# A change to a kernel

A Trainium2 kernel in raw Bass for eight cores. Each change is traced through the code before it is run; then its result is given, and at the end why.

## The inputs

From the reference program:

~~~python
kernel_name = 'mk_seq_preln_d1_jaxref_1024_a85ac7'
def setup_inputs(seed: int = 0):
    np.random.seed(seed)
    _w = jnp.asarray
    def _L0_attn_setup():
        import jax, jax.numpy as jnp
        import numpy as np
        N_HEAD = 16
        key = jax.random.key(seed)
        ks = jax.random.split(key, 5)
        B, T, C = (4, 1024, 1024)
        d = C // N_HEAD
        x = jax.random.normal(ks[0], (B, T, C), dtype=jnp.float32)
        w_attn = jax.random.normal(ks[1], (C, 3 * C), dtype=jnp.float32) * 0.02
        w_proj = jax.random.normal(ks[2], (C, C), dtype=jnp.float32) * 0.02
        embk = 0.02 * jax.random.normal(ks[3], (T, d), dtype=jnp.float32)
        embv = 0.02 * jax.random.normal(ks[4], (T, d), dtype=jnp.float32)
        return {'x': x, 'w_attn': w_attn, 'w_proj': w_proj, 'embk': embk, 'embv': embv}
    _L0_attn_in = _L0_attn_setup()
    def _L0_ffn_setup():
        import jax, jax.numpy as jnp
        import numpy as np
        B, S, D, H, E = (4, 2048, 1024, 2048, 8)
        key = jax.random.key(seed)
        ks = jax.random.split(key, 8)
        scale = 0.02
        return {'x': jax.random.normal(ks[0], (B, S, D), dtype=jnp.float32), 'Wr': jax.random.normal(ks[1], (D, E), dtype=jnp.float32) * scale, 'br': jnp.zeros((E,), dtype=jnp.float32), 'W1': jax.random.normal(ks[2], (E, D, H), dtype=jnp.float32) * scale, 'b1': jnp.zeros((E, H), dtype=jnp.float32), 'W2': jax.random.normal(ks[3], (E, H, D), dtype=jnp.float32) * scale, 'b2': jnp.zeros((E, D), dtype=jnp.float32)}
    _L0_ffn_in = _L0_ffn_setup()
    _d = {
        "L0_attn_x": _L0_attn_in["x"],
        "L0_attn_w_attn": _L0_attn_in["w_attn"],
        "L0_attn_w_proj": _L0_attn_in["w_proj"],
        "L0_attn_embk": _L0_attn_in["embk"],
        "L0_attn_embv": _L0_attn_in["embv"],
        "L0_ffn_Wr": _L0_ffn_in["Wr"],
        "L0_ffn_br": _L0_ffn_in["br"],
        "L0_ffn_W1": _L0_ffn_in["W1"],
        "L0_ffn_b1": _L0_ffn_in["b1"],
        "L0_ffn_W2": _L0_ffn_in["W2"],
        "L0_ffn_b2": _L0_ffn_in["b2"],
    }
    _x0 = _d["L0_attn_x"]
    _d["L0_attn_x"] = jax.random.normal(jax.random.fold_in(jax.random.key(seed), 1), (8, 2048, 1024), dtype=_x0.dtype)
    del _x0
    return _d
~~~

## The kernel

This version passes the check below. Parts that the changes do not touch are left out, as marked.

~~~python
import numpy as np
import ml_dtypes
import concourse.bass as bass
import concourse.mybir as mybir
from concourse.bass_utils import run_bass_kernel_spmd
from concourse.bass import AP
from contextlib import ExitStack
F32 = mybir.dt.float32
U32 = mybir.dt.uint32
I32 = mybir.dt.int32
BF16 = mybir.dt.bfloat16
AF = mybir.ActivationFunctionType
ALU = mybir.AluOpType
AXX = mybir.AxisListType.X
T = 2048
C = 1024
NT = 16
HD = 2048
NE = 8
NEGBIG = -1.0e30
NV = 256
NU = 128
ND = 1024
NK = 1152
WR = 1280
PAD = 384
NSLOT = 8
R_AHEAD = 9
Y_LAG = 8
REL = 2
NB = 15
NA = 8
XW = 1040
OUT = 1 << 20
NCONST = 14 * 16
NCROW = 8 + 7 + 64 + NB
WP = 4
FP = 16
class Ring:
    def __init__(self, size):
        self.at = {}
        self.uses = [0] * size
        self.n = 0
    def take(self, key):
        k = self.n % len(self.uses)
        self.n += 1
        self.at[key] = (k, self.uses[k])
        self.uses[k] += 1
def first_key(i):
    return max(0, (i - 8) * 128)
def chunks(n):
    return [(c, min(c + 512, n)) for c in range(0, n, 512)]
def projection_order():
    order = [("xtr", t, 0) for t in range(4)]
    for g in range(4):
        groups = [("q", g, p) for p in range(8)] + [("k", g, p) for p in range(8)] + [("v", g, s) for s in range(8)]
        for n, group in enumerate(groups):
            order.append(group)
            if g < 3 and n in (3, 8, 13, 18):
                order.append(("xtr", 4 * g + 4 + (n - 3) // 5, 0))
    return order
def distances(i):
    return min(i + 1, 8) * 128
def attention_order():
    order = [("r", v, c) for v in range(R_AHEAD) for c in range(len(chunks(distances(v // 16))))]
# ... lines 66 to 112 left out
def build():
    nc = bass.Bass("TRN2", target_bir_lowering=False)
    x_in = nc.dram_tensor("x", [T, C], F32, kind="ExternalInput").ap()
    w_attn = nc.dram_tensor("w_attn", [C, 3 * C], F32, kind="ExternalInput").ap()
    w_proj = nc.dram_tensor("w_proj", [C, C], F32, kind="ExternalInput").ap()
    ekr_in = nc.dram_tensor("ekr", [64, ND], F32, kind="ExternalInput").ap()
    evr_in = nc.dram_tensor("evr", [ND, 64], F32, kind="ExternalInput").ap()
    wr_in = nc.dram_tensor("wr", [128, 64], F32, kind="ExternalInput").ap()
    br_in = nc.dram_tensor("br", [1, NE], F32, kind="ExternalInput").ap()
    w1_in = nc.dram_tensor("w1", [NE * 128, 8 * HD], F32, kind="ExternalInput").ap()
    b1_in = nc.dram_tensor("b1", [NE * 128, 16], F32, kind="ExternalInput").ap()
    w2_in = nc.dram_tensor("w2", [NE * 128, 16 * C], F32, kind="ExternalInput").ap()
    b2_in = nc.dram_tensor("b2", [NE, C], F32, kind="ExternalInput").ap()
    eye_bf = nc.dram_tensor("eye_bf", [128, 128], BF16, kind="ExternalInput").ap()
    crow_in = nc.dram_tensor("crow", [1, NCROW], F32, kind="ExternalInput").ap()
    pcol_in = nc.dram_tensor("pcol", [128, 2], F32, kind="ExternalInput").ap()
    tokid_in = nc.dram_tensor("tokid", [128, NT], I32, kind="ExternalInput").ap()
    upper_in = nc.dram_tensor("upper", [128, 128], BF16, kind="ExternalInput").ap()
    y_out = nc.dram_tensor("y", [T, C], F32, kind="ExternalOutput").ap()
    xs_w = nc.dram_tensor("xs", [NB * 256, XW // 2], I32, kind="Internal").ap()
    xs = xs_w.bitcast(BF16)
    btab = nc.dram_tensor("btab", [40, C], BF16, kind="Internal").ap()
    x_spill = nc.dram_tensor("x_spill", [T, C], F32, kind="Internal").ap()
    rs = nc.dram_tensor("rs", [NSLOT * 2 * 128, WR], BF16, kind="Internal").ap()
    bm = nc.dram_tensor("bm", [NSLOT * 2 * 128, WR], BF16, kind="Internal").ap()
# ... lines 138 to 146 left out
        elif kind in ("q", "v", "r"):
            rbanks.take((kind, a, b))
        elif kind == "xtr":
            tbanks.take((kind, a))
        elif kind == "t":
            tbanks.take((kind, a))
            grp_no[a] = len(grp_no)
        elif kind in ("yt", "xt"):
            tbanks.take((kind, a))
        elif kind == "proj":
            for dc in range(2):
                banks.take((kind, a, dc))
        elif kind == "lg":
            banks.take((kind, a))
    bank_of = {key: (k, use) for key, (k, use) in banks.at.items()}
    bank_of.update({key: (2 + k, use) for key, (k, use) in rbanks.at.items()})
    with ExitStack() as gctx:
        E = gctx.enter_context
        def sem(name):
            return E(nc.semaphore(name))
        eye_sb = E(nc.sbuf_tensor("eye_sb", [128, 128], BF16))
        upper_sb = E(nc.sbuf_tensor("upper_sb", [128, 128], BF16))
        onesm_sb = E(nc.sbuf_tensor("onesm_sb", [128, 128], BF16))
        crow_sb = E(nc.sbuf_tensor("crow_sb", [128, NCROW], F32))
        pcol_sb = E(nc.sbuf_tensor("pcol_sb", [128, 2], F32))
        tokid_sb = E(nc.sbuf_tensor("tokid_sb", [128, NT], I32))
        br_sb = E(nc.sbuf_tensor("br_sb", [128, NE], F32))
        wr_sb = E(nc.sbuf_tensor("wr_sb", [128, 64], BF16))
        b1a_sb = E(nc.sbuf_tensor("b1a_sb", [128, NE * 16], F32))
        ekr_sb = E(nc.sbuf_tensor("ekr_sb", [128, ND], BF16))
        evf_sb = E(nc.sbuf_tensor("evf_sb", [128, 64], F32))
        st_sb = E(nc.sbuf_tensor("st_sb", [128, 64], F32))
        cst_sb = E(nc.sbuf_tensor("cst_sb", [128, 8], F32))
        mx_sb = E(nc.sbuf_tensor("mx_sb", [128, 2 * 16], F32))
        sum_sb = E(nc.sbuf_tensor("sum_sb", [128, 2 * 16], F32))
        ysc_sb = E(nc.sbuf_tensor("ysc_sb", [128, 2 * 16], F32))
        lg_sb = E(nc.sbuf_tensor("lg_sb", [128, 128], F32))
        xt_sb = E(nc.sbuf_tensor("xt_sb", [128, 2 * C], F32))
        s_const = sem("s_const")
        s_ms = sem("s_ms")
        s_fill = sem("s_fill")
        s_neg = sem("s_neg")
        s_zero = sem("s_zero")
        s_xsz = sem("s_xsz")
        s_x = [sem(f"s_x{k}") for k in range(2)]
        s_st = sem("s_st")
        s_rs = sem("s_rs")
        s_xn = sem("s_xn")
        s_wq = [sem(f"s_wq{k}") for k in range(3)]
        s_full = [sem(f"s_full{k}") for k in range(4)]
        s_free = [sem(f"s_free{k}") for k in range(4)]
        s_tfull = [sem(f"s_tfull{k}") for k in range(2)]
        s_tfree = [sem(f"s_tfree{k}") for k in range(2)]
        s_rw = [sem(f"s_rw{k}") for k in range(4)]
        s_rd = [sem(f"s_rd{k}") for k in range(3)]
        s_tab = sem("s_tab")
        s_exp = sem("s_exp")
        s_pw = [sem(f"s_pw{k}") for k in range(4)]
        s_bt = [sem(f"s_bt{k}") for k in range(3)]
        s_av = sem("s_av")
        s_ysd = sem("s_ysd")
        s_ys = sem("s_ys")
        s_wp = sem("s_wp")
        s_xq = [sem(f"s_xq{k}") for k in range(2)]
        s_spill = [sem(f"s_spill{k}") for k in range(2)]
        s_xn2 = sem("s_xn2")
        s_btab = sem("s_btab")
        s_bst = sem("s_bst")
        s_bld = sem("s_bld")
        s_rt = sem("s_rt")
        s_rexp = sem("s_rexp")
        s_rank = sem("s_rank")
        s_scat = sem("s_scat")
        s_wf = [sem(f"s_wf{k}") for k in range(4)]
        s_w1 = [sem(f"s_w1{k}") for k in range(2)]
        s_w2 = [sem(f"s_w2{k}") for k in range(2)]
        s_b1 = sem("s_b1")
        s_xr = [sem(f"s_xr{k}") for k in range(3)]
        s_xt = sem("s_xt")
        s_xb = sem("s_xb")
        s_meta = sem("s_meta")
        s_xg = [sem(f"s_xg{k}") for k in range(3)]
        s_h = sem("s_h")
        s_relu = sem("s_relu")
        s_o = sem("s_o")
        s_ev = sem("s_ev")
        s_y = [sem(f"s_y{k}") for k in range(3)]
        with ExitStack() as actx:
            A = actx.enter_context
            q_sb = A(nc.sbuf_tensor("q_sb", [128, NT * XW], BF16))
            pt_sb = A(nc.sbuf_tensor("pt_sb", [128, 3 * 1024], BF16))
            neg_sb = A(nc.sbuf_tensor("neg_sb", [128, 128], BF16))
            evr_sb = A(nc.sbuf_tensor("evr_sb", [128, 8 * 64], BF16))
            gap_sb = A(nc.sbuf_tensor("gap_sb", [128, 128], BF16))
            k_sb = A(nc.sbuf_tensor("k_sb", [128, 8 * T], BF16))
            v_sb = A(nc.sbuf_tensor("v_sb", [128, 16 * C], BF16))
            with ExitStack() as p1:
                B = p1.enter_context
                xnT = B(nc.sbuf_tensor("xnT", [128, 2 * 8 * 512], BF16))
                wqkv_sb = B(nc.sbuf_tensor("wqkv_sb", [128, 8 * 3072], BF16))
                xn_sb = B(nc.sbuf_tensor("xn_sb", [128, 2 * C], BF16))
                zero_sb = B(nc.sbuf_tensor("zero_sb", [128, WR // 2], BF16))
                fill_sb = B(nc.sbuf_tensor("fill_sb", [128, XW], BF16))
                btab_sb = B(nc.sbuf_tensor("btab_sb", [40, C], BF16))
                bt32_sb = B(nc.sbuf_tensor("bt32_sb", [40, C], F32))
            rel_sb = A(nc.sbuf_tensor("rel_sb", [128, 6 * (PAD + NK)], BF16))
            prv_sb = A(nc.sbuf_tensor("prv_sb", [128, 4 * ND], BF16))
            s_sb = A(nc.sbuf_tensor("s_sb", [128, 2 * T], F32))
            p_sb = A(nc.sbuf_tensor("p_sb", [128, 2 * 2 * T], BF16))
            bt_sb = A(nc.sbuf_tensor("bt_sb", [128, 6 * ND], BF16))
            wproj_sb = A(nc.sbuf_tensor("wproj_sb", [128, 8 * C], BF16))
            y_sb = A(nc.sbuf_tensor("y_sb", [128, C], BF16))
            yT_sb = A(nc.sbuf_tensor("yT_sb", [128, C], BF16))
            ps_s = [A(nc.psum_tensor(f"ps_s{k}", [128, 512], F32)) for k in range(4)]
            ps_t = [A(nc.psum_tensor(f"ps_t{k}", [128, 1024], BF16)) for k in range(2)]
            ps_y = [A(nc.psum_tensor(f"ps_y{k}", [128, 512], F32)) for k in range(2)]
        with ExitStack() as fctx:
            A = fctx.enter_context
            hT_sb = A(nc.sbuf_tensor("hT_sb", [128, 2 * 4096], BF16))
            xg_sb = A(nc.sbuf_tensor("xg_sb", [128, 3 * 2 * C], F32))
            w_sb = A(nc.sbuf_tensor("w_sb", [128, 2 * 32768], BF16))
            ohx_sb = A(nc.sbuf_tensor("ohx_sb", [40, NB * 128], BF16))
            bias_sb = A(nc.sbuf_tensor("bias_sb", [40, C], BF16))
            b1_sb = A(nc.sbuf_tensor("b1_sb", [128, NB * 16], F32))
            xb_sb = A(nc.sbuf_tensor("xb_sb", [128, 2 * C], BF16))
            xr_sb = A(nc.sbuf_tensor("xr_sb", [128, 3 * 2 * C], BF16))
            meta_sb = A(nc.sbuf_tensor("meta_sb", [128, NB * 4], I32))
            dp_sb = A(nc.sbuf_tensor("dp_sb", [128, 256], F32))
            oh_sb = A(nc.sbuf_tensor("oh_sb", [128, 128], BF16))
            r16_sb = A(nc.sbuf_tensor("r16_sb", [128, 5 * 16], F32))
            r8_sb = A(nc.sbuf_tensor("r8_sb", [128, 4 * 8], F32))
            cmp_sb = A(nc.sbuf_tensor("cmp_sb", [128, 8 * 23], F32))
            eb_sb = A(nc.sbuf_tensor("eb_sb", [128, 3 * NB], F32))
            pos_sb = A(nc.sbuf_tensor("pos_sb", [128, NT], U32))
            widx_sb = A(nc.sbuf_tensor("widx_sb", [128, NB], U32))
        steps = [n // 2 if n % 2 == 0 else NB - 1 - n // 2 for n in range(NB)]
        last_group = max(grp_no, key=grp_no.get)
        N_MS = 10
        N_NEG = NSLOT * 2 * 16
        q_f = q_sb[:].bitcast(F32).tensor
        q_i = q_sb[:].bitcast(I32).tensor
        def xt(i):
            return xt_sb[:, (i % 2) * C:(i % 2 + 1) * C]
        def xn(i):
            return xn_sb[:, (i % 2) * C:(i % 2 + 1) * C]
        ekr32 = v_sb[:, 0:2 * ND].bitcast(F32)
        evr32 = v_sb[:, 2 * ND:2 * ND + 1024].bitcast(F32)
        def xn2(i):
            return q_sb[:, i * XW:i * XW + C]
        def qT(v):
            i, h = divmod(v, 16)
            return q_sb[64 * (h % 2):64 * (h % 2) + 64, i * XW + h // 2 * 128:i * XW + (h // 2 + 1) * 128]
        def kT(v, a, b):
            h = v % 16
            return k_sb[64 * (h % 2):64 * (h % 2) + 64, h // 2 * T + a:h // 2 * T + b]
        def rel(v, a, b):
            o = v % 6 * (PAD + NK) + PAD
            return rel_sb[:, o + a:o + b]
        def prv(v, a, b):
            o = v % 4 * ND
            return prv_sb[:, o + a:o + b]
        def pw(v, a, b):
            o = v % 4 * T
            return p_sb[:, o + a:o + b]
        def group(key):
            v, g = key
            i = v // 16
            if g == REL:
                return bt_sb[:, v % 6 * ND:v % 6 * ND + distances(i)]
            return pw(v, g * 1024, min((g + 1) * 1024, (i + 1) * 128))
        def sums(v):
            o = v // 16 % 2 * 16 + v % 16
            return sum_sb[:, o:o + 1]
        def neg_max(v, n):
            o = v % 4 * 8 + n
            return mx_sb[:, o:o + 1]
        def key_chunks(v):
            return chunks((v // 16 + 1) * 128)
        def count(u, ring, by=16):
            return by * (u // ring + 1)
        def w1(q, k0, k1):
            return w_sb[:, q * 32768 + k0 * HD:q * 32768 + k1 * HD]
        def w2(q, m0, m1):
            return w_sb[:, q * 32768 + 16384 + m0 * C:q * 32768 + 16384 + m1 * C]
        def xb(n):
            return xb_sb[:]
        def xr(n):
            return xr_sb[:, (n % 3) * 2 * C:(n % 3 + 1) * 2 * C]
        def xbank(n, half):
            return ps_s[(10 * n + half) % 4][:].bitcast(BF16)
        def hbank(n, m):
            return ps_s[(10 * n + 2 + m // 2) % 4][:, m % 2 * 256:m % 2 * 256 + 256]
        def uses_done(eng, uses):
            n, rest = divmod(uses, 10)
            if rest <= 2:
                eng.wait_ge(s_xb, 2 * n + rest)
            else:
                eng.wait_ge(s_relu, 16 * n + 2 * (rest - 2))
        def hT(n, m):
            return hT_sb[:, (n % 2) * 4096 + m * 256:(n % 2) * 4096 + (m + 1) * 256]
        def xg(n, half):
            o = (n % 3 * 2 + half) * C
            return xg_sb[:, o:o + C]
        def meta_gate(n, half):
            o = (steps[n] * 2 + half) * 2
            return meta_sb[:, o:o + 1].bitcast(F32)
        def meta_token(n, half):
            o = (steps[n] * 2 + half) * 2
            return meta_sb[:, o + 1:o + 2].bitcast(U32)
        d_sb, pr_sb = dp_sb[:, 0:128], dp_sb[:, 128:256]
        def per_tile(t):
            return t.rearrange("p (i e) -> p i e", e=8)
        def spread_e(t16):
            return AP(t16.tensor, t16.offset, [t16.ap[0], [1, NT], [0, 8]])
        def spread_i(t8):
            return AP(t8.tensor, t8.offset, [t8.ap[0], [0, NT], [1, 8]])
        iota8 = crow_sb[:, 0:8]
        thr7 = crow_sb[:, 8:15]
        low88 = crow_sb[:, 15:79]
        bidx = crow_sb[:, 79:79 + NB]
        mx16, sum16, gate16, v16, pos16 = [r16_sb[:, k * 16:(k + 1) * 16] for k in range(5)]
        nb8, end8, s8, n8 = [r8_sb[:, k * 8:(k + 1) * 8] for k in range(4)]
        eb, same, wf = [eb_sb[:, k * NB:(k + 1) * NB] for k in range(3)]
        ps_rank = ps_y[1]
        ps_o = [ps_t[0][:].bitcast(F32), ps_t[1][:].bitcast(F32), ps_y[0][:], ps_y[1][:]]
        def bank_done(eng, key):
            k, use = bank_of[key]
            eng.wait_ge(s_free[k], use + 1)
        def bank_ready(eng, key):
            k, use = bank_of[key]
            eng.wait_ge(s_full[k], use + 1)
            return k
        def tbank_ready(eng, key):
            k, use = tbanks.at[key]
            eng.wait_ge(s_tfull[k], use + 1)
            return k
        def first_stage_over(eng):
            bank_ready(eng, ("v", 3, 7))
            eng.wait_ge(s_neg, 2 * N_NEG)
            eng.wait_ge(s_zero, N_NEG)
            eng.wait_ge(s_xsz, 16 * 2 * NB)
            eng.wait_ge(s_bst, 16)
        def sync_prog(sp):
            for t in range(NT):
                if t >= 2:
                    sp.wait_ge(s_xn, t - 1)
                sp.dma_start(out=xt(t), in_=x_in[t * 128:(t + 1) * 128, :]).then_inc(s_x[t % 2], 16)
            sp.wait_ge(s_ms, N_MS)
            for n in range(NSLOT * 2):
                sp.dma_start(out=rs[n * 128:(n + 1) * 128, 128 + ND:WR], in_=neg_sb[:]).then_inc(s_neg, 16)
                sp.dma_start(out=rs[n * 128:(n + 1) * 128, 0:128], in_=zero_sb[:, 0:128]).then_inc(s_neg, 16)
            for n in range(NSLOT * 2):
                sp.dma_start(out=bm[n * 128:(n + 1) * 128, 0:128], in_=zero_sb[:, 0:128]).then_inc(s_zero, 16)
            sp.wait_ge(s_fill, 2)
            for b in range(2 * NB):
                sp.dma_start(out=xs_w[b * 128:(b + 1) * 128, :], in_=fill_sb[:].bitcast(I32)).then_inc(s_xsz, 16)
            for kind, u, b in stage2:
                i = u // 8 if kind in ("rw", "rd", "pw", "bt") else u
                if kind in ("rw", "rd", "pw", "bt"):
                    lo, n = first_key(i), (i + 1) * 128
                    nn, nd = n - lo, distances(i)
                    slot = (u % NSLOT) * 2 * 128 * WR
                    dram_skew = [[WR - 1, 128], [128 * WR, 2], [1, nn]]
                if kind == "rw":
                    for v in (2 * u, 2 * u + 1):
                        for c in range(len(chunks(nd))):
                            bank_done(sp, ("r", v, c))
                    if u >= NSLOT:
                        sp.wait_ge(s_rd[(u - NSLOT) % 3], count(u - NSLOT, 3))
                    sp.dma_start(out=AP(rs.tensor, slot + 128 + ND - nd, [[WR, 128], [128 * WR, 2], [1, nd]]),
                                 in_=AP(prv_sb[:].tensor, (u % 2) * 2 * ND, [[4 * ND, 128], [ND, 2], [1, nd]])
                                 ).then_inc(s_rw[u % 4], 16)
                elif kind == "rd":
                    sp.wait_ge(s_rw[u % 4], count(u, 4))
                    if u == 0:
                        sp.wait_ge(s_neg, 2 * N_NEG)
                    if u >= 3:
                        for v in (2 * u - 6, 2 * u - 5):
                            bank_done(sp, ("qk", v, len(key_chunks(v)) - 1))
                    sp.dma_start(out=AP(rel_sb[:].tensor, (u % 3) * 2 * (PAD + NK) + PAD,
                                        [[6 * (PAD + NK), 128], [PAD + NK, 2], [1, nn]]),
                                 in_=AP(rs.tensor, slot + WR - 1 - nn, dram_skew)).then_inc(s_rd[u % 3], 16)
                elif kind == "pw":
                    sp.wait_ge(s_exp, 2 * u + 2)
                    if u == 0:
                        sp.wait_ge(s_zero, N_NEG)
                    if u >= NSLOT:
                        sp.wait_ge(s_bt[(u - NSLOT) % 3], count(u - NSLOT, 3))
                    sp.dma_start(out=AP(bm.tensor, slot + 128, [[WR, 128], [128 * WR, 2], [1, nn]]),
                                 in_=AP(p_sb[:].tensor, (u % 2) * 2 * T + lo, [[4 * T, 128], [T, 2], [1, nn]])
                                 ).then_inc(s_pw[u % 4], 16)
                elif kind == "bt":
                    sp.wait_ge(s_pw[u % 4], count(u, 4))
                    if u >= 3:
                        tbank_ready(sp, ("t", (2 * u - 5, REL)))
                    sp.dma_start(out=AP(bt_sb[:].tensor, (u % 3) * 2 * ND, [[6 * ND, 128], [ND, 2], [1, nd]]),
                                 in_=AP(bm.tensor, slot + 1 + nn - nd, [[WR + 1, 128], [128 * WR, 2], [1, nd]])
                                 ).then_inc(s_bt[u % 3], 16)
                elif kind == "xl":
                    if i >= 2:
# ... lines 447 to 468 left out
        def scalar_prog(act):
            act.wait_ge(s_ms, N_MS)
            def norm_scale(n):
                o = (n % 2) * 32
                act.wait_ge(s_st, 3 * (n + 1))
                act.activation(st_sb[:, o + 16:o + 17], st_sb[:, o + 14:o + 15], AF.Ln, bias=cst_sb[:, 0:1]).then_inc(s_rs, 1)
                act.wait_ge(s_rs, 2 * n + 1)
                act.activation(st_sb[:, o + 15:o + 16], st_sb[:, o + 16:o + 17], AF.Exp, bias=cst_sb[:, 2:3],
                               scale=cst_sb[:, 1:2]).then_inc(s_rs, 1)
# ... lines 478 to 534 left out
            def copy_rows(n):
                for half in range(2):
                    act.wait_ge(s_xt, 2 * n + half + 1)
                    if n >= 1:
                        act.wait_ge(s_h, 16 * n)
                    act.copy(xb(n).rearrange("p (k t) -> p k t", k=8)[:, :, half * 128:(half + 1) * 128],
                             xbank(n, half).rearrange("p (k t) -> p k t", k=8)).then_inc(s_xb, 1)
            act.wait_ge(s_b1, 2 * NE - 1)
            copy_rows(0)
            for n in range(NB):
# ... lines 545 to 551 left out
                if n + 1 < NB:
                    copy_rows(n + 1)
        def copy_group(eng, copy, key):
            n = grp_no[key]
            w = group(key).shape[1]
            k = tbank_ready(eng, ("t", key))
            if n >= 3:
                eng.wait_ge(s_av, n - 2)
            copy(pt_sb[:, (n % 3) * 1024:(n % 3) * 1024 + w], ps_t[k][:, 0:w]).then_inc(s_tfree[k], 1)
        def vector_prog(dve):
# ... lines 562 to 574 left out
            def norm_stats(n, src):
                o = (n % 2) * 32
                dve.bn_stats(st_sb[:, o:o + 6], src[:, 0:512]).then_inc(s_st, 1)
                dve.bn_stats(st_sb[:, o + 6:o + 12], src[:, 512:1024]).then_inc(s_st, 1)
                dve.wait_ge(s_st, 3 * n + 2)
                dve.bn_aggr(st_sb[:, o + 13:o + 15], st_sb[:, o:o + 12]).then_inc(s_st, 1)
            def norm_tile(t):
                o = (t % 2) * 32
                dve.wait_ge(s_x[t % 2], 16 * (t // 2 + 1))
                norm_stats(t, xt(t))
                dve.wait_ge(s_rs, 2 * t + 2)
                if t >= 2:
                    tbank_ready(dve, ("xtr", t - 2))
                dve.tensor_scalar(xn(t), xt(t), st_sb[:, o + 13:o + 14], st_sb[:, o + 15:o + 16],
                                  ALU.subtract, ALU.mult).then_inc(s_xn, 1)
# ... lines 590 to 609 left out
            for kind, u, b in stage2:
                if kind == "qk":
# ... lines 612 to 628 left out
                    dve.tensor_tensor_reduce(s_sb[:, u % 2 * T + a:u % 2 * T + e], ps_s[k][:, 0:e - a], bias, -1.0,
                                             3.0e38 if b == 0 else neg_max(u, b - 1), ALU.add, ALU.min,
                                             neg_max(u, b)).then_inc(s_free[k], 1)
                elif kind == "t" and grp_no[u] % 3 != 2:
# ... lines 633 to 666 left out
            dve.wait_ge(s_rt, 1)
            dve.tensor_reduce(mx16, per_tile(lg_sb[:]), axis=AXX, op=ALU.max).then_inc(s_rt, 1)
            dve.wait_ge(s_rt, 2)
            dve.tensor_tensor(per_tile(d_sb), per_tile(lg_sb[:]), spread_e(mx16), ALU.subtract).then_inc(s_rt, 1)
            dve.wait_ge(s_rt, 3)
            dve.scalar_tensor_tensor(per_tile(lg_sb[:]), per_tile(d_sb), 0.0, spread_i(iota8), ALU.is_ge, ALU.mult).then_inc(s_rt, 1)
            dve.wait_ge(s_rt, 4)
            dve.tensor_reduce(v16, per_tile(lg_sb[:]), axis=AXX, op=ALU.min).then_inc(s_rt, 1)
            dve.wait_ge(s_rt, 5)
            dve.tensor_tensor(per_tile(oh_sb[:]), spread_i(iota8), spread_e(v16), ALU.is_equal).then_inc(s_rt, 1)
# ... lines 677 to 748 left out
        def tensor_prog(pe):
            def bank_free(key):
                k, use = bank_of[key]
                if use > 0:
                    pe.wait_ge(s_free[k], use)
                return k
            def tbank_free(key):
                k, use = tbanks.at[key]
                if use > 0:
                    pe.wait_ge(s_tfree[k], use)
                return k
            def transposes(key, src, n):
                k = tbank_free(key)
                for cb in range(n):
                    ins = pe.transpose(ps_t[k][:, cb * 128:(cb + 1) * 128], src[:, cb * 128:(cb + 1) * 128], eye_sb[:])
                ins.then_inc(s_tfull[k], 1)
# ... lines 765 to 799 left out
                              start=True, stop=True).then_inc(s_full[k], 1)
                elif kind == "qk":
                    a, e = key_chunks(u)[b]
                    k = bank_free(("qk", u, b))
                    pe.matmul(ps_s[k][:, 0:e - a], qT(u), kT(u, a, e), start=True, stop=True).then_inc(s_full[k], 1)
                elif kind == "t":
                    v, g = u
                    if g == REL:
                        pe.wait_ge(s_bt[v // 2 % 3], count(v // 2, 3))
                    else:
                        pe.wait_ge(s_exp, v + 1)
                    transposes(("t", u), group(u), group(u).shape[1] // 128)
                elif kind == "av":
                    v, g = u
                    i, h = divmod(v, 16)
                    tk, use = tbanks.at[("t", u)]
                    pe.wait_ge(s_tfree[tk], use + 1)
                    opens = h % 8 == 0 and g == 0
                    if opens and i >= 1:
                        pe.wait_ge(s_ys, 2 * (i - 1) + h // 8 + 1)
                    o = (grp_no[u] % 3) * 1024
                    nt = group(u).shape[1] // 128
                    for j in range(nt):
                        if g == REL:
                            val = evr_sb[:, (8 - nt + j) * 64:(9 - nt + j) * 64]
                        else:
                            val = v_sb[:, (8 * g + j) * C + h * 64:(8 * g + j) * C + (h + 1) * 64]
                        ins = pe.matmul(ps_y[h // 8][:, (h % 8) * 64:(h % 8 + 1) * 64], pt_sb[:, o + j * 128:o + (j + 1) * 128],
                                        val, start=(opens and j == 0), stop=(g == REL and h % 8 == 7 and j == nt - 1),
                                        skip_group_check=True)
                    ins.then_inc(s_av, 1)
                elif kind == "yt":
                    pe.wait_ge(s_ys, 2 * u + 2)
                    transposes(("yt", u), y_sb[:], 8)
                elif kind == "proj":
                    tk, use = tbanks.at[("yt", u)]
                    pe.wait_ge(s_tfree[tk], use + 1)
                    if u == 0:
                        pe.wait_ge(s_wp, 128)
                    for dc in range(2):
                        k = bank_free(("proj", u, dc))
                        for kk in range(8):
                            ins = pe.matmul(ps_s[k][:], yT_sb[:, kk * 128:(kk + 1) * 128],
                                            wproj_sb[:, kk * C + dc * 512:kk * C + (dc + 1) * 512],
                                            start=(kk == 0), stop=(kk == 7))
                        ins.then_inc(s_full[k], 1)
                elif kind == "xt":
                    pe.wait_ge(s_xn2, u + 1)
                    transposes(("xt", u), xn2(u), 8)
                elif kind == "lg":
                    tk, use = tbanks.at[("xt", u)]
                    pe.wait_ge(s_tfree[tk], use + 1)
                    k = bank_free(("lg", u))
                    for kk in range(8):
                        ins = pe.matmul(ps_s[k][:, 0:8], yT_sb[:, kk * 128:(kk + 1) * 128], wr_sb[:, kk * 8:(kk + 1) * 8],
                                        start=(kk == 0), stop=(kk == 7))
                    ins.then_inc(s_full[k], 1)
            pe.wait_ge(s_rt, 6)
            pe.matmul(ps_rank[:, 0:128], upper_sb[:], oh_sb[:], start=True, stop=False, skip_group_check=True)
            for d in range(1, 17):
                ins = pe.matmul(ps_rank[:, d * 8:136], onesm_sb[:], oh_sb[:, 0:(17 - d) * 8],
                                start=False, stop=(d == 16), skip_group_check=True)
            ins.then_inc(s_rank, 1)
            def first_loaded(j):
                for k in range(4):
                    pe.wait_ge(s_wf[k], FP * 4 * (j + 1))
            def onehot(n):
                b = steps[n]
                return ohx_sb[:, b * 128:(b + 1) * 128]
            def second(n):
                q = n % 2
                if n < 2:
                    first_loaded(2 * n + 1)
                else:
                    pe.wait_ge(s_w2[q], 16 * WP * (n // 2))
                pe.wait_ge(s_relu, 16 * n + 16)
                for half in range(2):
                    for dc in range(2):
                        if n >= 1:
                            pe.wait_ge(s_ev, 4 * (n - 1) + 2 * half + dc + 1)
                        for m in range(16):
                            pe.matmul(ps_o[2 * half + dc], hT(n, m)[:, half * 128:(half + 1) * 128],
                                      w2(q, m, m + 1)[:, dc * 512:(dc + 1) * 512], start=(m == 0), stop=False)
                        pe.matmul(ps_o[2 * half + dc], onehot(n), bias_sb[:, dc * 512:(dc + 1) * 512],
                                  start=False, stop=True).then_inc(s_o, 1)
            pe.wait_ge(s_rt, 30)
            pe.wait_ge(s_bld, 16)
            for k in range(2):
                pe.wait_ge(s_free[k], banks.uses[k])
                pe.wait_ge(s_free[2 + k], rbanks.uses[k])
            def rows(n):
                pe.wait_ge(s_xr[n % 3], 16 * (n // 3 + 1))
                for half in range(2):
                    if 10 * n + half >= 4:
                        uses_done(pe, 10 * n + half - 3)
                    for cb in range(8):
                        ins = pe.transpose(xbank(n, half)[:, cb * 128:(cb + 1) * 128],
                                           xr(n)[:, half * C + cb * 128:half * C + (cb + 1) * 128], eye_sb[:])
                    ins.then_inc(s_xt, 1)
            rows(0)
            for n in range(NB):
                q = n % 2
                if n in (1, 2):
                    second(n - 1)
                if n < 2:
                    first_loaded(2 * n)
                else:
                    pe.wait_ge(s_w1[q], 16 * WP * (n // 2))
                pe.wait_ge(s_xb, 2 * n + 2)
                for m in range(16):
                    if m % 2 == 0 and 10 * n + m // 2 >= 2:
                        uses_done(pe, 10 * n + 2 + m // 2 - 3)
                    for kk in range(8):
                        ins = pe.matmul(hbank(n, m),
                                        w1(q, kk, kk + 1)[:, m * 128:(m + 1) * 128],
                                        xb(n)[:, kk * 256:(kk + 1) * 256], start=(kk == 0), stop=(kk == 7))
                    ins.then_inc(s_h, 1)
                if n + 1 < NB:
                    rows(n + 1)
                if n >= 3:
                    second(n - 1)
            second(NB - 1)
        def gpsimd_prog(gp):
            gp.dma_start(out=eye_sb[:], in_=eye_bf).then_inc(s_const, 16)
            gp.dma_start(out=ekr32[0:64, :], in_=ekr_in).then_inc(s_const, 16)
            gp.dma_start(out=ekr32[64:128, :], in_=ekr_in).then_inc(s_const, 16)
            for j in range(3):
                for k in range(8):
                    gp.dma_start(out=wqkv_sb[:, k * 3072 + j * C:k * 3072 + (j + 1) * C],
                                 in_=w_attn[k * 128:(k + 1) * 128, j * C:(j + 1) * C]).then_inc(s_wq[j], 16)
                if j == 0:
                    gp.dma_start(out=evr32.rearrange("p (n d) -> p n d", d=64),
                                 in_=evr_in.rearrange("(n p) d -> p n d", p=128)).then_inc(s_const, 16)
                    gp.dma_start(out=evf_sb[:], in_=AP(evr_in.tensor, 0, [[0, 128], [1, 64]])).then_inc(s_const, 16)
                    gp.dma_start(out=upper_sb[:], in_=upper_in).then_inc(s_const, 16)
                    gp.dma_start(out=crow_sb[:], in_=AP(crow_in.tensor, 0, [[0, 128], [1, NCROW]])).then_inc(s_const, 16)
                    gp.dma_start(out=pcol_sb[:], in_=pcol_in).then_inc(s_const, 16)
                    gp.dma_start(out=tokid_sb[:], in_=tokid_in).then_inc(s_const, 16)
                    gp.dma_start(out=br_sb[:], in_=AP(br_in.tensor, 0, [[0, 128], [1, NE]])).then_inc(s_const, 16)
                    gp.dma_start(out=wr_sb[:], in_=wr_in).then_inc(s_const, 16)
                    gp.dma_start(out=b1a_sb[:].rearrange("p (e m) -> p e m", m=16),
                                 in_=b1_in.rearrange("(e p) m -> p e m", p=128)).then_inc(s_const, 16)
                    for r in (0, 32):
                        gp.dma_start(out=bt32_sb[r:r + 8, :], in_=b2_in).then_inc(s_const, 16)
            gp.memset(btab_sb[:], 0.0).then_inc(s_btab, 1)
            gp.wait_ge(s_btab, 1)
            gp.wait_ge(s_const, NCONST)
            gp.tensor_copy(btab_sb[0:8, :], bt32_sb[0:8, :]).then_inc(s_btab, 1)
            gp.tensor_copy(btab_sb[32:40, :], bt32_sb[32:40, :]).then_inc(s_btab, 1)
            gp.wait_ge(s_btab, 3)
            gp.tensor_tensor(bt32_sb[32:40, :], bt32_sb[32:40, :], btab_sb[32:40, :], ALU.subtract).then_inc(s_btab, 1)
            gp.wait_ge(s_btab, 4)
            gp.tensor_copy(btab_sb[32:40, :], bt32_sb[32:40, :]).then_inc(s_btab, 1)
            gp.wait_ge(s_btab, 5)
            gp.dma_start(out=btab, in_=btab_sb[:]).then_inc(s_bst, 16)
            first_stage_over(gp)
            for k in range(8):
                gp.dma_start(out=wproj_sb[:, k * C:(k + 1) * C], in_=w_proj[k * 128:(k + 1) * 128, :]).then_inc(s_wp, 16)
            def first_weights(j, e, k0=0, k1=FP):
                w_in, cols = (w1_in, w1(j // 2, 0, 8)) if j % 2 == 0 else (w2_in, w2(j // 2, 0, 16))
                for k in range(k0, k1):
                    if j > 0 or k >= 4:
                        gp.wait_ge(s_wf[k % 4], FP * 4 * j + 16 * (k // 4))
                    w = 16384 // FP
                    gp.dma_start(out=cols[:, k * w:(k + 1) * w], in_=w_in[e * 128:(e + 1) * 128, k * w:(k + 1) * w]
                                 ).then_inc(s_wf[k % 4], 16)
            bank_ready(gp, ("qk", NV - 1, len(key_chunks(NV - 1)) - 1))
            first_weights(0, 0)
            gp.wait_ge(s_av, grp_no[NV - 1, 1] + 1)
            first_weights(1, 0)
            reg_sorted = gp.to_reg(NB * 256 - 1)
            reg_expert = gp.to_reg(NE * 128 - 1)
            reg_token = gp.to_reg(T - 1)
            gp.wait_ge(s_xsz, 16 * 2 * NB)
            gp.wait_ge(s_rt, 22)
            for i in range(NT):
                if i % 2 == 1:
                    first_weights(2, NE - 1, i // 2, i // 2 + 1)
                gp.indirect_dma_start(xs_w, bass.IndirectOffsetOnAxis(pos_sb[:, i:i + 1], 0),
                                      q_sb[:, i * XW:(i + 1) * XW].bitcast(I32), None,
                                      bounds_check=reg_sorted, oob_is_err=False).then_inc(s_scat, 16)
            def weights1(n):
                b = steps[n]
                for k in range(WP):
                    gp.indirect_dma_start(w1(n % 2, 8 // WP * k, 8 // WP * (k + 1)), None, w1_in,
                                          bass.IndirectOffsetOnAxis(widx_sb[:, b:b + 1], 0), element_offset=16384 // WP * k,
                                          bounds_check=reg_expert, oob_is_err=False).then_inc(s_w1[n % 2], 16)
            def weights2(n):
                b = steps[n]
                for k in range(WP):
                    gp.indirect_dma_start(w2(n % 2, 16 // WP * k, 16 // WP * (k + 1)), None, w2_in,
                                          bass.IndirectOffsetOnAxis(widx_sb[:, b:b + 1], 0), element_offset=16384 // WP * k,
                                          bounds_check=reg_expert, oob_is_err=False).then_inc(s_w2[n % 2], 16)
            def rows_out(n):
                for half in range(2):
                    gp.wait_ge(s_ev, 4 * n + 2 * half + 2)
                    gp.indirect_dma_start(y_out, bass.IndirectOffsetOnAxis(meta_token(n, half), 0), xg(n, half), None,
                                          bounds_check=reg_token, oob_is_err=False).then_inc(s_y[n % 3], 16)
            def residual(n):
                if n >= 3:
                    gp.wait_ge(s_y[n % 3], 32 * (n // 3))
                for half in range(2):
                    gp.indirect_dma_start(xg(n, half), None, x_spill, bass.IndirectOffsetOnAxis(meta_token(n, half), 0),
                                          bounds_check=reg_token, oob_is_err=False).then_inc(s_xg[n % 3], 16)
            first_weights(2, NE - 1, NT // 2)
            gp.wait_ge(s_scat, 16 * NT)
            for k in range(2):
                gp.wait_ge(s_spill[k], 16 * NT // 2)
            gp.wait_ge(s_meta, 16)
            residual(0)
            first_weights(3, NE - 1)
            residual(1)
            gp.wait_ge(s_rt, 29)
            for n in range(NB):
                if n >= 2:
                    residual(n)
                if n + 2 < NB:
                    gp.wait_ge(s_h, 16 * (n + 1))
                    weights1(n + 2)
                if n >= 1:
                    if n + 1 < NB:
                        gp.wait_ge(s_o, 4 * n)
                        weights2(n + 1)
                    rows_out(n - 1)
            rows_out(NB - 1)
        with nc.Block() as block:
            block.sync(sync_prog)
            block.scalar(scalar_prog)
            block.vector(vector_prog)
            block.tensor(tensor_prog)
            block.gpsimd(gpsimd_prog)
    mybir.codegen_inst_isa_subclasses(nc)
    return nc
def _host_consts():
    bf = ml_dtypes.bfloat16
    eye = np.eye(128, dtype=np.float32).astype(bf)
    crow = np.concatenate([np.arange(8) - 8, 256 * np.arange(1, 8), np.tril(np.ones((8, 8))).reshape(-1),
                           np.arange(NB)]).astype(np.float32)[None]
    pcol = np.stack([np.arange(128), np.full(128, -1)], axis=1).astype(np.float32)
    pcol[0:8, 1] = np.arange(8)
    pcol[32:40, 1] = np.arange(8)
    tokid = (np.arange(NT)[None] * 128 + np.arange(128)[:, None]).astype(np.int32)
    upper = np.triu(np.ones((128, 128), dtype=np.float32), 1).astype(bf)
    return dict(eye_bf=eye, crow=crow, pcol=pcol, tokid=tokid, upper=upper)
def by_partition(w, n):
    w = np.asarray(w, dtype=np.float32)
    return np.ascontiguousarray(w.reshape(w.shape[0], n, 128, w.shape[2]).transpose(0, 2, 1, 3).reshape(w.shape[0] * 128, -1))
_BUILD_CACHE = {}
def _get_nc():
    if "nc" not in _BUILD_CACHE:
        _BUILD_CACHE["nc"] = build()
    return _BUILD_CACHE["nc"]
def kernel(L0_attn_x, L0_attn_w_attn, L0_attn_w_proj, L0_attn_embk, L0_attn_embv,
           L0_ffn_Wr, L0_ffn_br, L0_ffn_W1, L0_ffn_b1, L0_ffn_W2, L0_ffn_b2):
    x = np.ascontiguousarray(np.asarray(L0_attn_x, dtype=np.float32))
    w_attn = np.ascontiguousarray(np.asarray(L0_attn_w_attn, dtype=np.float32))
    w_proj = np.ascontiguousarray(np.asarray(L0_attn_w_proj, dtype=np.float32))
    embk = np.asarray(L0_attn_embk, dtype=np.float32)
    embv = np.asarray(L0_attn_embv, dtype=np.float32)
    wr = by_partition(np.asarray(L0_ffn_Wr)[None], C // 128)
    br = np.ascontiguousarray(np.asarray(L0_ffn_br, dtype=np.float32).reshape(1, NE))
    w1 = by_partition(L0_ffn_W1, C // 128)
    b1 = by_partition(np.asarray(L0_ffn_b1)[:, :, None], HD // 128)
    w2 = by_partition(L0_ffn_W2, HD // 128)
    b2 = np.ascontiguousarray(np.asarray(L0_ffn_b2, dtype=np.float32))
    far_first = ND - 1 - np.arange(ND)
    ekr = np.ascontiguousarray(embk[far_first].T)
# ... lines 1067 to 1075 left out
~~~

## The check

Each version is built for the chip and then run in the instruction-level simulator with its race detector on. The run must end, and the outputs must be finite and agree with the reference within bounds. A version can fail by a data race, a semaphore race, a deadlock, NaN or inf, wrong values, a read of memory that it has not written, or a refusal by the build. The simulator fills memory that was never written with NaN and refuses most reads of bytes that still belong to an earlier tile.

## Change 1, to the kernel above

~~~diff
--- before.py
+++ after.py
@@ -218,8 +218,6 @@
         s_rank = sem("s_rank")
         s_scat = sem("s_scat")
         s_wf = [sem(f"s_wf{k}") for k in range(4)]
-        s_w1 = [sem(f"s_w1{k}") for k in range(2)]
-        s_w2 = [sem(f"s_w2{k}") for k in range(2)]
         s_b1 = sem("s_b1")
         s_xr = [sem(f"s_xr{k}") for k in range(3)]
         s_xt = sem("s_xt")
@@ -369,6 +367,12 @@
         eb, same, wf = [eb_sb[:, k * NB:(k + 1) * NB] for k in range(3)]
         ps_rank = ps_y[1]
         ps_o = [ps_t[0][:].bitcast(F32), ps_t[1][:].bitcast(F32), ps_y[0][:], ps_y[1][:]]
+        def piece_loaded(eng, j, k):
+            eng.wait_ge(s_wf[k], FP * 4 * 4 + 16 * (j + 1))
+        def layer1(n):
+            return max(0, 2 * n - 5)
+        def layer2(n):
+            return 2 * n - 2
         def bank_done(eng, key):
             k, use = bank_of[key]
             eng.wait_ge(s_free[k], use + 1)
@@ -871,7 +875,8 @@
                 if n < 2:
                     first_loaded(2 * n + 1)
                 else:
-                    pe.wait_ge(s_w2[q], 16 * WP * (n // 2))
+                    for k in range(WP):
+                        piece_loaded(pe, layer2(n), k)
                 pe.wait_ge(s_relu, 16 * n + 16)
                 for half in range(2):
                     for dc in range(2):
@@ -904,7 +909,8 @@
                 if n < 2:
                     first_loaded(2 * n)
                 else:
-                    pe.wait_ge(s_w1[q], 16 * WP * (n // 2))
+                    for k in range(WP):
+                        piece_loaded(pe, layer1(n), k)
                 pe.wait_ge(s_xb, 2 * n + 2)
                 for m in range(16):
                     if m % 2 == 0 and 10 * n + m // 2 >= 2:
@@ -978,18 +984,27 @@
                 gp.indirect_dma_start(xs_w, bass.IndirectOffsetOnAxis(pos_sb[:, i:i + 1], 0),
                                       q_sb[:, i * XW:(i + 1) * XW].bitcast(I32), None,
                                       bounds_check=reg_sorted, oob_is_err=False).then_inc(s_scat, 16)
+            def few_under_way(j, k):
+                if j == 0:
+                    piece_loaded(gp, -1, k)
+                if k >= 2:
+                    piece_loaded(gp, j, k - 2)
+                elif j >= 1:
+                    piece_loaded(gp, j - 1, k + 2)
             def weights1(n):
                 b = steps[n]
                 for k in range(WP):
+                    few_under_way(layer1(n), k)
                     gp.indirect_dma_start(w1(n % 2, 8 // WP * k, 8 // WP * (k + 1)), None, w1_in,
                                           bass.IndirectOffsetOnAxis(widx_sb[:, b:b + 1], 0), element_offset=16384 // WP * k,
-                                          bounds_check=reg_expert, oob_is_err=False).then_inc(s_w1[n % 2], 16)
+                                          bounds_check=reg_expert, oob_is_err=False).then_inc(s_wf[k], 16)
             def weights2(n):
                 b = steps[n]
                 for k in range(WP):
+                    few_under_way(layer2(n), k)
                     gp.indirect_dma_start(w2(n % 2, 16 // WP * k, 16 // WP * (k + 1)), None, w2_in,
                                           bass.IndirectOffsetOnAxis(widx_sb[:, b:b + 1], 0), element_offset=16384 // WP * k,
-                                          bounds_check=reg_expert, oob_is_err=False).then_inc(s_w2[n % 2], 16)
+                                          bounds_check=reg_expert, oob_is_err=False).then_inc(s_wf[k], 16)
             def rows_out(n):
                 for half in range(2):
                     gp.wait_ge(s_ev, 4 * n + 2 * half + 2)
~~~

### Trace

1. The hunks, in order.
 - Hunk 1 drops the semaphores `s_w1[0..1]` and `s_w2[0..1]`.
 - Hunk 2 adds `piece_loaded(eng, j, k)`, a wait on `s_wf[k]` for `FP * 4 * 4 + 16 * (j + 1)`, and the numberings `layer1(n) = max(0, 2n - 5)` and `layer2(n) = 2n - 2`.
 - Hunk 3 makes `second(n)` on the tensor queue, for n >= 2, wait on `s_wf[0..3]` for `layer2(n)`.
 - Hunk 4 does the same for the first layer, with `layer1(n)`.
 - Hunk 5 adds `few_under_way(j, k)`, calls it before each weight gather, and moves the gathers' increments to `s_wf[k]`. Buffers, gather indices and shapes are unchanged.

2. Names. The printed lines have no remaining use of `s_w1` or `s_w2`: the two waits and the two increments are all replaced. Parts of `scalar_prog`, `sync_prog`, `attention_order` and `kernel` are left out and are not guessed at. `w1(...)` and `w2(...)` are slice helpers and remain. `WP` is 4, so k runs 0..3 and `s_wf[k]` always exists.

3. Is the base of 256 right? `first_weights(j, ...)` runs with j = 0, 1, 2, 3, and each runs k over 0..15 in total. For j = 2 the range is split: k = 0..7 through `i // 2` at odd i, then `first_weights(2, NE - 1, NT // 2)` for 8..15. Each j therefore gives four increments of 16 to every `s_wf[k % 4]`, that is 64. Four of them make 256 = `FP * 4 * 4`. `piece_loaded(gp, -1, k)` asks for exactly 256, and all calls of `first_weights` precede the loop (`first_weights(3, NE - 1)` stands before `residual(1)`). The base agrees.

4. Can two DMAs on one `s_wf[k]` be in flight together? The Trainium skill's DMA page warns that DMAs sharing a semaphore in flight can meet a count early, and that only the full 16 shows that data has landed.
 - Piece (j, 0) waits for (j-1, 2), which was issued only after (j-1, 0) landed.
 - Piece (j, 1) waits for (j-1, 3), issued after (j-1, 1) landed.
 - Piece (j, 2) waits for (j, 0), issued after (j-1, 2) landed. Piece (j, 3) follows in the same way through (j, 1).
 - At j = 0 every k first waits for 256.
 So, as long as the numbering follows the issue order, each `s_wf[k]` has one DMA in flight. The line `piece_loaded(gp, j - 1, k + 2)` closes that concern.

5. The first loads' waits on the tensor queue: `first_loaded(j)` asks for `FP * 4 * (j + 1)`, at most 256 for j = 3. No gather increments `s_wf` before 256 has been reached, because of `piece_loaded(gp, -1, k)`. Gathers can only raise the value further, so these waits still mean what they did.

6. Does the numbering follow the issue order? The loop in `gpsimd_prog`, run by hand:
 - n = 0: `weights1(2)`, first gather layer, position 0. `layer1(2) = max(0, -1) = 0`.
 - n = 1: `weights1(3)`, position 1, `layer1(3) = 1`; then `weights2(2)`, position 2, `layer2(2) = 2`.
 - n = 2: `weights1(4)`, position 3, number 3; then `weights2(3)`, position 4, number 4.
 - n = 6: `weights1(8)`, position 11, number 11; then `weights2(7)`, position 12, number 12.
 These agree. Each trip from n = 1 on contributes one `weights1` and one `weights2`, which is what the step of 2 assumes.

7. The last trips, with NB = 15.
 - n = 12: `n + 2 = 14 < 15`, so `weights1(14)` is position 23, number 2*14 - 5 = 23. Then `weights2(13)` is position 24, number 24.
 - n = 13: `n + 2 = 15` fails `if n + 2 < NB`, so there is no `weights1(15)`. `n + 1 = 14 < 15`, so `weights2(14)` runs at position 25. Its number is `layer2(14) = 26`.
 - n = 14: neither runs.
 The number 25 belongs to a layer that is never issued. What does this do to the waits?

8. `few_under_way(26, 0)` has j >= 1 and k < 2, so it calls `piece_loaded(gp, 25, 2)`: wait for `s_wf[2] >= 256 + 16 * 26 = 672`. At this point 25 gather layers have been issued, and each raised `s_wf[2]` by 16: 256 + 400 = 656. The one remaining increment of `s_wf[2]` is piece 2 of `weights2(14)` itself, which stands after this wait on the same gpsimd queue. In the printed code every increment of `s_wf` is in `first_weights`, `weights1` or `weights2`, all in `gpsimd_prog`. The wait is never met.

9. Could an unseen increment supply the missing 16? The passing version's `first_weights` waits on `s_wf[k % 4]` with its exact running counts, and its total is 256 after its last call, so a further incrementer in the left-out lines would have upset those waits. This reading needs none of the unseen lines.

10. The tensor side shows the same miscount independently. `second(14)` waits with `layer2(14) = 26` for `256 + 16 * 27 = 688` on each `s_wf[k]`. Twenty-six layers (13 of each kind, n = 2..14) could give at most 256 + 416 = 672. So even without the gpsimd stall the tensor queue would stop there.

11. Remaining places, briefly. Reuse of the weight slots keeps its guards: `gp.wait_ge(s_h, 16 * (n + 1))` before `weights1(n + 2)` and `gp.wait_ge(s_o, 4 * n)` before `weights2(n + 1)`. At n = 2 the tensor queue reaches `layer1(2) = 0`, 272 on each `s_wf`, supplied at n = 0 of the gpsimd loop; no earlier cycle appears, since the throttle waits only for gathers already issued. At n = 14 the first layer needs number 23, 256 + 384 = 640, which is reached. No operand or buffer changed, so no fresh legality or space issue arises.

12. Weighing. Data ordering and single use of each semaphore hold up to position 24. After that gpsimd stops on every schedule, waiting for 672 on `s_wf[2]` with 656 there, and the tensor queue stops before the last block's second layer. The forecast is a deadlock near the end of the expert loop, certain on every schedule, with no earlier fault found.

Verdict before the run: it deadlocks (chance of passing: 3 in 100).

### Result

The version deadlocked.

~~~text
DeadlockException: Deadlock detected!
simulate(): machine quiescent with 5 timeline(s) still parked — deadlock:
  Core 0: PL waits for an instruction of its own.
  Core 0: PL is stuck at I-27715 (EventSemaphore, just before kernel.py:1005): s_wf2 (Sem160) is 656 and must be >= 672. PL I-27720 (DMACopy, kernel.py:1005) would add 16, but comes 5 instructions after this wait, on the same engine.
  Core 0: PE is stuck at I-27104 (EventSemaphore, just after kernel.py:888): s_wf0 (Sem158) is 656 and must be >= 688. PL I-27716 (DMACopy, kernel.py:1005) would add 16, but comes 1 instruction after I-27715, where PL is stuck. What has yet to be added would bring it only to 672.
  Core 0: SP is stuck at I-2241 (EventSemaphore, just after kernel.py:465): s_y0 (Sem176) is 128 and must be >= 160. PL I-27724 (DMACopy, kernel.py:1011) would add 16, but comes 9 instructions after I-27715, where PL is stuck; 1 more instruction would add to it.
  Core 0: ACT is stuck at I-27744 (EventSemaphore, just after kernel.py:554): barrier_Pool_Activation_PE_DVE_SP_release (Sem97) is 0 and must be >= 1. PL I-27753 (EventSemaphore) would add 4, but comes 26 instructions after I-27715, where PL is stuck.
  Core 0: DVE is stuck at I-10084 (EventSemaphore, just before kernel.py:751): s_xg2 (Sem171) is 128 and must be >= 160. PL I-27728 (DMACopy, kernel.py:1017) would add 16, but comes 13 instructions after I-27715, where PL is stuck; 1 more instruction would add to it.
~~~

## Trying a fix

Step 7 found it: `layer2(14)` is 26 at position 25. So PL waits for 672 on `s_wf2`, which holds 656, and PE for 688 on `s_wf0`, which can reach only 672; step 10 gives that second half. SP, ACT and DVE are parked behind PL.

~~~diff
--- before.py
+++ after.py
@@ -373,5 +373,5 @@
             return max(0, 2 * n - 5)
         def layer2(n):
-            return 2 * n - 2
+            return min(2 * n - 2, 2 * NB - 5)
         def bank_done(eng, key):
             k, use = bank_of[key]
~~~

With NB = 15 the cap is 25. It leaves layers 2 to 13 at 2 to 24 and gives layer 14 position 25. The throttle then asks for 656 on `s_wf[2]`, already issued, and `second(14)` for 672, which the last gathers supply. Each semaphore still has one gather in flight, and both queues use the same numbering. The run had come to the last gather layer without a race report, so only the short tail is new. Chance of passing: 95 in 100.

The patched version passed the check.

The pass confirms that number 25 for `layer2(14)` ends both waits and that no fault lay hidden behind the stop; the patched version was not run on a chip. The patch cures the miscount: the merged `s_wf` count and the throttle both stay, and no wait is added. Only `layer2(14)` changes, and the printed code shows no other place to mend. The pass does not measure how many gathers are in flight.

## Why change 1 failed

The rule comes from the code: a wait can be met only if increments that do not stand behind it reach its target. A formula that numbers gathers for one running count must therefore skip what the issue loop skips.

Before the change `s_w2[n % 2]` counted only the second-layer gathers of one slot. A first-layer gather left out at the end of the loop could not shift its target.

A chip would hang too: the unpatched targets cannot be reached on any schedule, and the Trainium skill's page on debugging hangs names an unsatisfiable semaphore wait as a usual cause. Chip not run.

The trace in hindsight. Steps 7 and 8 decided it, and the message confirms step 10's second stop. The patched version has neither.

One sentence of step 6 is false: that each trip from n = 1 on contributes one `weights1` and one `weights2` fails at n = 13 and n = 14, as step 7 then finds. The base of 256, the total of 26 gather layers, and the values 272 and 640 in step 11 all recount correctly.

Step 9 is an inference about left-out lines, so its last sentence is false, and its reason is too weak: an increment that came after the last call of `first_weights` would upset none of their waits. The message supports its conclusion by printing 656 for both semaphores and saying that what is yet to be added brings `s_wf0` only to 672.

Step 4's claim of one DMA in flight per semaphore follows from the printed waits for numbers up to 24, and in the patched version for 25 as well. The deadlock does not test it at the last layer; the patched version's pass, with the race detector on, agrees with it.

To carry over. Where a change merges several semaphores into one running count and numbers the events by a formula, recount the formula against the issue loop at its last trips, where a guard such as `if n + 2 < NB` drops an event.
